# A change to a kernel

A Trainium2 kernel in raw Bass. Each change is traced through the code before it is run; then its result is given, and at the end why.

## The inputs

From the reference program:

~~~python
kernel_name = 'mk_dlrm_tower_d1_rec_r8_5de726'
~~~

The reference program's inputs, by name, type and shape:

~~~text
dense_ctx: float32 [1024, 16]
ids: int32 [1024, 32]
tbl_0: float32 [125000, 64]
tbl_1: float32 [125000, 64]
tbl_2: float32 [12500, 64]
tbl_3: float32 [1250, 64]
tbl_4: float32 [1000, 64]
tbl_5: float32 [1000, 64]
tbl_6: float32 [12500, 64]
tbl_7: float32 [1000, 64]
tbl_8: float32 [1250, 64]
tbl_9: float32 [1250, 64]
tbl_10: float32 [125000, 64]
tbl_11: float32 [12500, 64]
tbl_12: float32 [1250, 64]
tbl_13: float32 [1000, 64]
tbl_14: float32 [12500, 64]
tbl_15: float32 [1250, 64]
tbl_16: float32 [1250, 64]
tbl_17: float32 [1250, 64]
tbl_18: float32 [1000, 64]
tbl_19: float32 [1250, 64]
tbl_20: float32 [1250, 64]
tbl_21: float32 [1250, 64]
tbl_22: float32 [1250, 64]
tbl_23: float32 [1000, 64]
tbl_24: float32 [1000, 64]
tbl_25: float32 [1000, 64]
tbl_26: float32 [1250, 64]
tbl_27: float32 [12500, 64]
tbl_28: float32 [12500, 64]
tbl_29: float32 [1250, 64]
tbl_30: float32 [12500, 64]
tbl_31: float32 [1250, 64]
W_top1: float32 [512, 512]
b_top1: float32 [512]
W_top2: float32 [512, 256]
b_top2: float32 [256]
W_top3: float32 [256, 1]
L0_rec_kernel: float32 [64, 496, 64]
~~~

## The kernel

This version passes the check below. Lines that stand in the diff are not repeated here, as marked.

~~~python
# ... lines 1 to 111 stand in the diff
            return ctx.enter_context(nc.sbuf_tensor(name, shape, dt))
        def pb(name, shape):
            return ctx.enter_context(nc.psum_tensor(name, shape, F32))
        def sem(name):
            return ctx.enter_context(nc.semaphore(name))
        ids_sb = sb("ids_sb", [P, TILES, FIELDS], I32)
        ident_sb = sb("ident_sb", [P, P])
# ... lines 119 to 498 stand in the diff
        "b2": get["b_top2"].reshape(MT2, P).T,
        "w3": get["W_top3"].reshape(MT2, P).T,
        "ident": np.eye(P, dtype=np.float32),
        "selector": selector,
    }
    arrays |= {f"tbl_{f}": get[f"tbl_{f}"] for f in range(FIELDS)}
    arrays = {f"in_{name}": np.ascontiguousarray(a) for name, a in arrays.items()}
    nc = bacc.Bacc("TRN2", target_bir_lowering=False, num_devices=1)
    aps = {name[3:]: nc.dram_tensor(name, a.shape, mybir.dt.from_np(a.dtype), kind="ExternalInput").ap()
           for name, a in arrays.items()}
    y = nc.dram_tensor("out_y", (BATCH, 1), F32, kind="ExternalOutput").ap()
    tables = [aps.pop(f"tbl_{f}") for f in range(FIELDS)]
    interaction_tower(nc, tables=tables, y=y, **aps)
    r = run_bass_kernel_spmd(nc, [arrays], core_ids=[0])
    return r.results[0]["out_y"]
~~~

## The check

Each version is built for the chip and then run in the instruction-level simulator with its race detector on. The run must end, and the outputs must be finite and agree with the reference within bounds. A version can fail by a data race, a semaphore race, a deadlock, NaN or inf, wrong values, a read of memory that it has not written, or a refusal by the build. The simulator fills memory that was never written with NaN and refuses most reads of bytes that still belong to an earlier tile.

## Change 1, to the kernel above

~~~diff
--- before.py
+++ after.py
@@ -1,111 +1,56 @@
 from contextlib import ExitStack
-from functools import cache
 import numpy as np
 import concourse.bass as bass
 from concourse import mybir
 F32 = mybir.dt.float32
-F32R = mybir.dt.float32r
 I32 = mybir.dt.int32
 ALU = mybir.AluOpType
 ACT = mybir.ActivationFunctionType
 P = 128
 BATCH, FIELDS, EMBED, DENSE = 1024, 32, 64, 16
 HIDDEN1, HIDDEN2 = 512, 256
-HALVES = 2
-HB = BATCH // HALVES
-SUBS = HB // P
+CHUNK = 256
+CHUNKS = BATCH // CHUNK
+SUBS = CHUNK // P
 TILES = BATCH // P
 COUPLES = FIELDS // 2
-NCOUPLE = HALVES * COUPLES
-MIXED = 2
-def block_list():
-    blocks = []
-    for m in range(COUPLES):
-        even, odd = 2 * m, 2 * m + 1
-        whole = m - m % 2
-        blocks += [(even, 2 * c, 2 * c + 1, c, m) for c in range(whole)]
-        if m % 2:
-            blocks.append((even, even - 2, odd - 2, m - 1, m))
-            blocks.append((even - 2, odd, odd - 2, COUPLES + 1, m))
-        blocks += [(odd, 2 * c, 2 * c + 1, c, m) for c in range(whole)]
-        if m % 2:
-            blocks.append((odd, even, odd - 2, COUPLES, m))
-    return blocks
-BLOCKS = block_list()
-NBLK = len(BLOCKS)
-QUAD = 4
-QUADS = NBLK // QUAD
-NPASS = HALVES * QUADS
-GROUP_QUADS = P // (2 * QUAD)
-GROUPS = -(-QUADS // GROUP_QUADS)
-SEL_WIDTH = 2 * GROUP_QUADS - 2 + 32
+QUADS = FIELDS // 4
+NQUAD = CHUNKS * QUADS
 MT1, MT2 = HIDDEN1 // P, HIDDEN2 // P
-K_RING, S_RING, E_RING, G_RING, Y_RING, B_RING = 3, 5, 5, 4, 6, 3
-LOAD_AHEAD, HI_AHEAD, LO_AHEAD = 6, 3, 2
-REDUCED = 2
-CHUNK_QUADS = 3
-LOADS = [(h * QUADS + first, min(CHUNK_QUADS, QUADS - first)) for h in range(HALVES)
-         for first in range(0, QUADS, CHUNK_QUADS)]
-LOAD_OF = [(n, x - first) for n, (first, count) in enumerate(LOADS) for x in range(first, first + count)]
-NEEDED = [next((b for b, block in enumerate(BLOCKS) if block[4] == m), 0) for m in range(COUPLES)]
-NEEDED_TO = [max(b for b, block in enumerate(BLOCKS) if block[0] // 2 == m) + 1 for m in range(COUPLES)]
-DIRECT = 5
-GATHERED_FIRST, GATHER_FROM, GATHER_EVERY = 11, 17, (3.75, 3.75)
-TRANSPOSE_AFTER = 5
-SPLIT_AHEAD, SPLIT_APART = 3, 2
-@cache
-def split_wish(n):
-    h, m = divmod(n, COUPLES)
-    at = h * QUADS + NEEDED[m] // QUAD - (0 if n < DIRECT else SPLIT_AHEAD)
-    return min(at, split_wish(n + 1) - SPLIT_APART) if GATHERED_FIRST <= n < NCOUPLE - 1 else at
-@cache
-def split_pass(n):
-    at = [split_wish(n), split_pass(n - 1) if n else 0]
-    if n >= E_RING:
-        ph, pm = divmod(n - E_RING, COUPLES)
-        at.append((ph * NBLK + NEEDED_TO[pm] - 1) // QUAD + 1)
-    return max(at)
-POOL_SHARE = [(0, 0), (17, 5), (18, 3), (56, 4), (96, 6), (104, 9)]
-def gather_pass(n):
-    late = max(n - COUPLES, 0)
-    pace = int(GATHER_FROM + GATHER_EVERY[0] * (n - late - GATHERED_FIRST) + GATHER_EVERY[1] * late)
-    return max(pace if n >= GATHERED_FIRST else 0, transpose_pass(n - G_RING) + 1 if n >= G_RING else 0)
-@cache
-def transpose_pass(n):
-    return max(min(gather_pass(n) + TRANSPOSE_AFTER, split_pass(n)) if n >= GATHERED_FIRST else split_pass(n),
-               transpose_pass(n - 1) if n else 0)
-GATHERED_AT, TRANSPOSED_AT, SPLIT_AT = ([[n for n in range(NCOUPLE) if at(n) == x] for x in range(NPASS)]
-                                        for at in (gather_pass, transpose_pass, split_pass))
-MIXES = [(h, m) for h in range(HALVES) for m in range(1, COUPLES, 2)]
-MIX_AHEAD = 3
-def mixed_done(h, m):
-    return h * NBLK + NEEDED[m - 1] if m > 1 else 0
-def mix_pass(h, m):
-    first = next(b for b, block in enumerate(BLOCKS) if block[3] >= COUPLES and block[4] == m)
-    at = [h * QUADS + first // QUAD - MIX_AHEAD, transpose_pass(h * COUPLES + m)]
-    if mixed_done(h, m):
-        at.append((mixed_done(h, m) - 1) // QUAD + 1)
-    return max(at)
-def moved_count(n):
-    return sum(k >= DIRECT for k in range(n % E_RING, n + 1, E_RING))
-def lo_by_pool(x):
-    share = [s for first, s in POOL_SHARE if first <= x][-1]
-    return (x + 1) * share // 10 > x * share // 10
-def lo_count(x, pool):
-    return sum(lo_by_pool(k) == pool for k in range(x + 1))
-def prepared_at(x, ahead):
-    return range(0 if x == 0 else x + ahead, min(x + ahead + 1, NPASS))
-FILLED = [(h * QUADS + min(GROUP_QUADS * (g + 1), QUADS) - 1, h, g) for h in range(HALVES) for g in range(GROUPS)]
+W = 2 * CHUNK
+def unit_list():
+    units = []
+    for k in range(QUADS):
+        units.append((k, None, None))
+        for m in (2 * k, 2 * k + 1):
+            units += [(k, m, 2 * cp) for cp in range(k)]
+    return units
+UNITS = unit_list()
+NU = len(UNITS)
+NUNIT = CHUNKS * NU
+FIRST_OF = [k * k for k in range(QUADS)]
+BIL_RING, PROD_RING, IN_RING, GATHER_RING = 3, 10, 2, 6
+BATCH_UNITS = 4
+BATCHES = NUNIT // BATCH_UNITS
+GROUP_BATCHES = 8
+GROUPS = 2
+REDUCE_LAG = 2
+SEL_WIDTH = 30 + 32
+K_DMA = 8
+def z_row(slot):
+    s = slot % 64
+    return slot // 64, 32 * (s % 4) + 2 * (s // 4)
 def pair_index(i, j):
     return i * (2 * FIELDS - i - 1) // 2 + j - i - 1
-def z_row(b, s):
-    g, r = divmod(b, GROUP_QUADS * QUAD)
-    return g, 32 * (r % QUAD) + 2 * (r // QUAD) + s
-FREE_ROWS = [(GROUPS - 1, 32 * c + 2 * (QUADS % GROUP_QUADS), 32 - 2 * (QUADS % GROUP_QUADS)) for c in range(QUAD)]
-PIECES = [("l1", n) for n in range(MT1)] + [("l2", n) for n in range(MT2)] + [("l3", 0)]
-HEAD_PASSES = [6, 8, 10, 12, 14, 16, 18]
-HEAD_AT = {QUADS + at: i for i, at in enumerate(HEAD_PASSES)}
-def interaction_tower(nc, ids, tables, dense_rows, k_blocks, w1, b1, w2, b2, w3, ident, selector, y):
+def transpose_unit(n):
+    q, k = divmod(n, QUADS)
+    first = q * NU + FIRST_OF[k]
+    return max(first - 3, 0) if n else 0
+TRANSPOSED_AT = [[n for n in range(NQUAD) if transpose_unit(n) == u] for u in range(NUNIT)]
+PIECES = ["l1a", "l1b", "l2", "l3"]
+PIECE_UNITS = [6, 10, 14, 18]
+HEAD_AT = {(q + 1) * NU + u: (q, i) for q in range(CHUNKS - 1) for i, u in enumerate(PIECE_UNITS)}
+def interaction_tower(nc, ids, tables, dense_rows, k_all, w1, b1, w2, b2, w3, ident, selector, y):
     ctx = ExitStack()
     with ctx:
         def sb(name, shape, dt=F32):
@@ -119,380 +64,301 @@
         sel_sb = sb("sel_sb", [P, SEL_WIDTH])
         b1_sb = sb("b1_sb", [P, MT1])
         b2_sb = sb("b2_sb", [P, MT2])
-        w1_sb = sb("w1_sb", [P, GROUPS, HIDDEN1])
+        w1_sb = sb("w1_sb", [P, 2 * GROUPS, HIDDEN1])
         w2_sb = sb("w2_sb", [P, MT1, HIDDEN2])
         w3_sb = sb("w3_sb", [P, MT2])
-        gathered = sb("gathered", [P, G_RING, SUBS, P])
-        k_raw = sb("k_raw", [P, K_RING, CHUNK_QUADS, QUAD * P])
-        k_hi = sb("k_hi", [P, S_RING, QUAD * P], F32R)
-        k_lo = sb("k_lo", [P, S_RING, QUAD * P], F32R)
-        emb = sb("emb", [P, HALVES, COUPLES + MIXED, HB])
-        split = sb("split", [P, E_RING, 2, HB], F32R)
-        couple_hi = sb("couple_hi", [P, 2, HB], F32R)
-        couple_lo = sb("couple_lo", [P, 2, HB], F32R)
-        prod = sb("prod", [P, Y_RING, 2, HB])
-        z_sb = sb("z_sb", [P, GROUPS, HB])
-        h1_sb = sb("h1_sb", [P, MT1, HB])
-        h2_sb = sb("h2_sb", [P, MT2, HB])
+        k_sb = sb("k_sb", [P, 2 * NU, P])
+        gathered = sb("gathered", [P, GATHER_RING, SUBS, 2 * P])
+        emb = sb("emb", [P, 2, COUPLES, CHUNK])
+        prod = sb("prod", [P, PROD_RING, 2, W])
+        inner = sb("inner", [P, IN_RING, W])
+        z_sb = sb("z_sb", [P, GROUPS, W])
+        h1_sb = sb("h1_sb", [P, MT1, CHUNK])
+        h2_sb = sb("h2_sb", [P, MT2, CHUNK])
         y_sb = sb("y_sb", [P, TILES])
-        bil = [pb(f"bil{i}", [P, 2, HB]) for i in range(B_RING)]
-        z_ps = pb("z_ps", [P, HB])
-        side_ps = pb("side_ps", [P, HB])
-        bil_banks = [bil[i // 2][:, i % 2, :] for i in range(2 * B_RING)]
+        bil = [pb(f"bil{i}", [P, 2, W]) for i in range(BIL_RING)]
+        z_ps = pb("z_ps", [P, W])
+        side_ps = pb("side_ps", [P, W])
         ids_loaded = sem("ids_loaded")
         consts_loaded = sem("consts_loaded")
         head_loaded = sem("head_loaded")
-        couple_gathered = [sem(f"couple_gathered{i}") for i in range(G_RING)]
-        k_loaded = [sem(f"k_loaded{i}") for i in range(K_RING)]
-        couple_transposed = sem("couple_transposed")
+        k_loaded = [sem(f"k_loaded{k}") for k in range(QUADS)]
+        quad_gathered = [sem(f"quad_gathered{i}") for i in range(GATHER_RING)]
+        quad_transposed = sem("quad_transposed")
         emb_kept = sem("emb_kept")
-        couple_hi_ready = sem("couple_hi_ready")
-        emb_hi = sem("emb_hi")
-        mixed_kept = sem("mixed_kept")
-        emb_lo = sem("emb_lo")
-        emb_moved = [sem(f"emb_moved{i}") for i in range(E_RING)]
-        k_hi_ready = sem("k_hi_ready")
-        k_lo_by_dve = sem("k_lo_by_dve")
-        k_lo_by_pool = sem("k_lo_by_pool")
-        block_done = sem("block_done")
-        duo_multiplied = sem("duo_multiplied")
-        pass_reduced = sem("pass_reduced")
+        unit_done = sem("unit_done")
+        unit_multiplied = sem("unit_multiplied")
+        batch_reduced = sem("batch_reduced")
+        inner_cleared = sem("inner_cleared")
+        dense_placed = [sem(f"dense_placed{i}") for i in range(IN_RING)]
         z_copied = sem("z_copied")
-        dense_placed = sem("dense_placed")
         head_done = sem("head_done")
         head_kept = sem("head_kept")
         y_stored = sem("y_stored")
         block = ctx.enter_context(nc.Block())
+        def batch_of(unit):
+            return unit // BATCH_UNITS
+        def inner_unit(n):
+            q, k = divmod(n, QUADS)
+            return q * NU + FIRST_OF[k]
         @block.sync
         def _(sp):
             sp.dma_start(ids_sb[:, :, :], ids.rearrange("(p t) f -> p t f", p=P)).then_inc(ids_loaded, 16)
-            def load_weights(n):
-                if n >= K_RING:
-                    last = sum(LOADS[n - K_RING]) - 1
-                    sp.wait_ge(k_hi_ready, last + 1)
-                    sp.wait_ge(k_lo_by_dve, lo_count(last, False))
-                    if lo_count(last, True):
-                        sp.wait_ge(k_lo_by_pool, lo_count(last, True))
-                first, count = LOADS[n]
-                width = QUAD * P
-                src = k_blocks[:, first % QUADS * width:(first % QUADS + count) * width]
-                for d in range(2):
-                    dst = k_raw[d * EMBED:(d + 1) * EMBED, n % K_RING, 0:count, :].rearrange("p q n -> p (q n)")
-                    sp.dma_start(dst, src).then_inc(k_loaded[n % K_RING], 16)
-            def move_lo(n):
-                sp.wait_ge(emb_lo, n + 1)
-                sp.dma_start(split[EMBED:P, n % E_RING, 0, :].bitcast(F32), couple_lo[0:EMBED, n % 2, :].bitcast(F32))\
-                  .then_inc(emb_moved[n % E_RING], 16)
-                sp.dma_start(split[0:EMBED, n % E_RING, 1, :].bitcast(F32), couple_lo[EMBED:P, n % 2, :].bitcast(F32))\
-                  .then_inc(emb_moved[n % E_RING], 16)
-            def place_dense(h):
-                sp.wait_ge(z_copied, (h + 1) * GROUPS)
-                f = 0
-                for g, row, rows in FREE_ROWS:
-                    sp.dma_start(z_sb[row:row + rows, g, :], dense_rows[f:f + rows, h * HB:(h + 1) * HB])\
-                      .then_inc(dense_placed, 16)
-                    f += rows
-            load_weights(0)
+            def load_k(k):
+                for first in range(2 * k * k, 2 * (k + 1) * (k + 1), K_DMA):
+                    last = min(first + K_DMA, 2 * (k + 1) * (k + 1))
+                    sp.dma_start(k_sb[:, first:last, :].rearrange("p n h -> p (n h)"),
+                                 k_all[:, first * P:last * P]).then_inc(k_loaded[k], 16)
+            def place_dense(n):
+                q, k = divmod(n, QUADS)
+                if n < IN_RING:
+                    sp.wait_ge(inner_cleared, 1)
+                else:
+                    sp.wait_ge(batch_reduced, batch_of(inner_unit(n - IN_RING)) + 1)
+                for s in range(2):
+                    sp.dma_start(inner[s * EMBED:s * EMBED + 1, n % IN_RING, CHUNK:W],
+                                 dense_rows[2 * k + s:2 * k + s + 1, q * CHUNK:(q + 1) * CHUNK])\
+                      .then_inc(dense_placed[n % IN_RING], 16)
+            load_k(0)
             sp.dma_start(ident_sb[:, :], ident).then_inc(consts_loaded, 16)
             sp.dma_start(sel_sb[:, :], selector).then_inc(consts_loaded, 16)
-            load_weights(1)
-            load_weights(2)
+            for n in range(IN_RING):
+                place_dense(n)
+            for k in range(1, 4):
+                load_k(k)
+            for k in range(4, QUADS):
+                sp.wait_ge(emb_kept, k - 3)
+                load_k(k)
             sp.dma_start(w1_sb[:, :, :], w1.rearrange("(g p) n -> p g n", p=P)).then_inc(head_loaded, 16)
             sp.dma_start(w2_sb[:, :, :], w2.rearrange("(g p) n -> p g n", p=P)).then_inc(head_loaded, 16)
             sp.dma_start(w3_sb[:, :], w3).then_inc(head_loaded, 16)
             sp.dma_start(b1_sb[:, :], b1).then_inc(head_loaded, 16)
             sp.dma_start(b2_sb[:, :], b2).then_inc(head_loaded, 16)
-            for x in range(NPASS):
-                for n in SPLIT_AT[x]:
-                    if n >= DIRECT:
-                        move_lo(n)
-                if x == QUADS + 1:
-                    place_dense(0)
-                for n, (first, _) in enumerate(LOADS):
-                    if n >= K_RING and first - LOAD_AHEAD == x:
-                        load_weights(n)
-            place_dense(HALVES - 1)
-            sp.wait_ge(head_kept, HALVES * len(PIECES))
+            for n in range(IN_RING, NQUAD):
+                place_dense(n)
+            sp.wait_ge(head_kept, CHUNKS * (MT1 + MT2 + 1))
             sp.dma_start(y.rearrange("(p t) o -> p (t o)", p=P), y_sb[:, :]).then_inc(y_stored, 16)
             sp.wait_ge(y_stored, 16)
         @block.gpsimd
         def _(pool):
-            def gather_couple(n):
-                h, m = divmod(n, COUPLES)
-                if n >= G_RING:
-                    pool.wait_ge(couple_transposed, n - G_RING + 1)
-                for s in range(2):
+            pool.wait_ge(ids_loaded, 16)
+            for n in range(NQUAD):
+                q, k = divmod(n, QUADS)
+                if n >= GATHER_RING:
+                    pool.wait_ge(quad_transposed, n - GATHER_RING + 1)
+                for f in range(4):
                     for t in range(SUBS):
-                        f = 2 * m + s
+                        field = 4 * k + f
                         pool.indirect_dma_start(
-                            gathered[:, n % G_RING, t, s * EMBED:(s + 1) * EMBED], None, tables[f],
-                            bass.IndirectOffsetOnAxis(ap=ids_sb[:, h * SUBS + t, f:f + 1], axis=0),
-                        ).then_inc(couple_gathered[n % G_RING], 16)
-            def split_lo(s):
-                load, at = LOAD_OF[s]
-                pool.wait_ge(k_hi_ready, s + 1)
-                pool.tensor_tensor(k_lo[:, s % S_RING, :], k_raw[:, load % K_RING, at, :],
-                                   k_hi[:, s % S_RING, :].bitcast(F32), ALU.subtract).then_inc(k_lo_by_pool, 1)
-            pool.wait_ge(ids_loaded, 16)
-            for x in range(NPASS):
-                for n in GATHERED_AT[x]:
-                    gather_couple(n)
-                for s in prepared_at(x, LO_AHEAD):
-                    if lo_by_pool(s):
-                        split_lo(s)
+                            gathered[:, n % GATHER_RING, t, f * EMBED:(f + 1) * EMBED], None, tables[field],
+                            bass.IndirectOffsetOnAxis(ap=ids_sb[:, q * SUBS + t, field:field + 1], axis=0),
+                        ).then_inc(quad_gathered[n % GATHER_RING], 16)
         @block.scalar
         def _(act):
-            def split_hi(s):
-                load, at = LOAD_OF[s]
-                act.wait_ge(k_loaded[load % K_RING], 32 * (load // K_RING + 1))
-                if s >= S_RING:
-                    act.wait_ge(block_done, QUAD * (s - S_RING + 1))
-                act.activation(k_hi[:, s % S_RING, :], k_raw[:, load % K_RING, at, :], ACT.Copy)\
-                   .then_inc(k_hi_ready, 1)
-            def keep_couple(n):
-                act.wait_ge(couple_transposed, n + 1)
-                act.activation(emb[:, n // COUPLES, n % COUPLES, :], side_ps[:, :], ACT.Copy).then_inc(emb_kept, 1)
-            def split_couple_hi(n):
-                h, m = divmod(n, COUPLES)
-                act.wait_ge(emb_kept, n + 1)
-                if n >= DIRECT:
-                    act.wait_ge(emb_lo, n - 1)
-                    act.activation(couple_hi[:, n % 2, :], emb[:, h, m, :], ACT.Copy).then_inc(couple_hi_ready, 1)
-                if n >= E_RING:
-                    ph, pm = divmod(n - E_RING, COUPLES)
-                    act.wait_ge(block_done, ph * NBLK + NEEDED_TO[pm])
-                act.activation(split[0:EMBED, n % E_RING, 0, :], emb[0:EMBED, h, m, :], ACT.Copy)
-                act.activation(split[EMBED:P, n % E_RING, 1, :], emb[EMBED:P, h, m, :], ACT.Copy).then_inc(emb_hi, 1)
-            def mix(h, m):
-                if mixed_done(h, m):
-                    act.wait_ge(duo_multiplied, (mixed_done(h, m) + 1) // 2)
-                act.wait_ge(emb_kept, h * COUPLES + m + 1)
-                for i in range(MIXED):
-                    act.activation(emb[0:EMBED, h, COUPLES + i, :], emb[i * EMBED:(i + 1) * EMBED, h, m, :], ACT.Copy)
-                for i in range(MIXED):
-                    last = act.activation(emb[EMBED:P, h, COUPLES + i, :], emb[EMBED:P, h, m - 1, :], ACT.Copy)
-                last.then_inc(mixed_kept, 1)
-            def copy_z(i):
-                last, h, g = FILLED[i]
-                act.wait_ge(pass_reduced, last + 1)
-                if h:
-                    act.wait_ge(head_done, (h - 1) * len(PIECES) + MT1)
+            def keep_quad(n):
+                q, k = divmod(n, QUADS)
+                act.wait_ge(quad_transposed, n + 1)
+                if q >= 2:
+                    act.wait_ge(unit_multiplied, (q - 1) * NU)
+                act.activation(emb[:, q % 2, 2 * k:2 * k + 2, :].rearrange("p c b -> p (c b)"), side_ps[:, :],
+                               ACT.Copy).then_inc(emb_kept, 1)
+            def copy_z(q, g):
+                act.wait_ge(batch_reduced, (q * GROUPS + g + 1) * GROUP_BATCHES)
+                if q:
+                    act.wait_ge(head_done, (q - 1) * len(PIECES) + 2)
                 act.activation(z_sb[:, g, :], z_ps[:, :], ACT.Copy).then_inc(z_copied, 1)
-            def keep_head(h, i, bank):
-                act.wait_ge(head_done, h * len(PIECES) + i + 1)
-                layer, n = PIECES[i]
-                if layer == "l1":
-                    out = act.activation(h1_sb[:, n, :], bank, ACT.Relu, bias=b1_sb[:, n:n + 1])
-                elif layer == "l2":
-                    out = act.activation(h2_sb[:, n, :], bank, ACT.Relu, bias=b2_sb[:, n:n + 1])
-                else:
-                    out = act.activation(y_sb[:, h * SUBS:(h + 1) * SUBS], bank[:, 0:SUBS], ACT.Copy)
-                out.then_inc(head_kept, 1)
-            for x in range(NPASS):
-                if x == 0:
-                    for s in prepared_at(x, HI_AHEAD):
-                        split_hi(s)
-                for n in sorted({*TRANSPOSED_AT[x], *SPLIT_AT[x]}):
-                    if n in TRANSPOSED_AT[x]:
-                        keep_couple(n)
-                    if n in SPLIT_AT[x]:
-                        split_couple_hi(n)
-                for h, m in MIXES:
-                    if mix_pass(h, m) == x:
-                        mix(h, m)
-                if x > 0:
-                    for s in prepared_at(x, HI_AHEAD):
-                        split_hi(s)
-                for i, (last, _, _) in enumerate(FILLED):
-                    if last + 1 == x:
-                        copy_z(i)
-                if x == QUADS:
-                    act.wait_ge(head_loaded, 16 * 5)
-                if x in HEAD_AT:
-                    keep_head(0, HEAD_AT[x], side_ps[:, :])
-            copy_z(len(FILLED) - 1)
+            def keep_head(q, i, banks):
+                act.wait_ge(head_done, q * len(PIECES) + i + 1)
+                if PIECES[i] in ("l1a", "l1b"):
+                    for j in range(2):
+                        n = 2 * i + j
+                        act.activation(h1_sb[:, n, :], banks[:, j * CHUNK:(j + 1) * CHUNK], ACT.Relu,
+                                       bias=b1_sb[:, n:n + 1]).then_inc(head_kept, 1)
+                elif PIECES[i] == "l2":
+                    for n in range(MT2):
+                        act.activation(h2_sb[:, n, :], banks[:, n * CHUNK:(n + 1) * CHUNK], ACT.Relu,
+                                       bias=b2_sb[:, n:n + 1]).then_inc(head_kept, 1)
+                else:
+                    act.activation(y_sb[:, q * SUBS:(q + 1) * SUBS], banks[:, 0:SUBS], ACT.Copy).then_inc(head_kept, 1)
+            act.wait_ge(head_loaded, 16 * 5)
+            for u in range(NUNIT):
+                for n in TRANSPOSED_AT[u]:
+                    keep_quad(n)
+                if u in HEAD_AT:
+                    keep_head(*HEAD_AT[u], side_ps)
+                done = u - REDUCE_LAG
+                if done >= 0 and (done + 1) % (BATCH_UNITS * GROUP_BATCHES) == 0:
+                    copy_z(done // NU, done % NU // (BATCH_UNITS * GROUP_BATCHES))
+            copy_z(CHUNKS - 1, GROUPS - 1)
             for i in range(len(PIECES)):
-                keep_head(HALVES - 1, i, bil_banks[i % len(bil_banks)])
+                keep_head(CHUNKS - 1, i, bil[i % BIL_RING][:, 0, :])
         @block.vector
         def _(dve):
-            def split_lo(s):
-                load, at = LOAD_OF[s]
-                dve.wait_ge(k_hi_ready, s + 1)
-                dve.tensor_tensor(k_lo[:, s % S_RING, :], k_raw[:, load % K_RING, at, :],
-                                  k_hi[:, s % S_RING, :].bitcast(F32), ALU.subtract).then_inc(k_lo_by_dve, 1)
-            def split_couple(n):
-                h, m = divmod(n, COUPLES)
-                dve.wait_ge(emb_hi, n + 1)
-                dve.tensor_tensor(split[EMBED:P, n % E_RING, 0, :], emb[0:EMBED, h, m, :],
-                                  split[0:EMBED, n % E_RING, 0, :].bitcast(F32), ALU.subtract)
-                dve.tensor_tensor(split[0:EMBED, n % E_RING, 1, :], emb[EMBED:P, h, m, :],
-                                  split[EMBED:P, n % E_RING, 1, :].bitcast(F32), ALU.subtract).then_inc(emb_lo, 1)
-            def split_couple_for_dma(n):
-                h, m = divmod(n, COUPLES)
-                dve.wait_ge(couple_hi_ready, n - DIRECT + 1)
-                if moved_count(n - 2):
-                    dve.wait_ge(emb_moved[(n - 2) % E_RING], 32 * moved_count(n - 2))
-                dve.tensor_tensor(couple_lo[:, n % 2, :], emb[:, h, m, :],
-                                  couple_hi[:, n % 2, :].bitcast(F32), ALU.subtract).then_inc(emb_lo, 1)
-            def multiply(d):
-                h, b = divmod(2 * d, NBLK)
-                (_, _, _, ta, _), (_, _, _, tb, last_couple) = BLOCKS[b:b + 2]
-                dve.wait_ge(block_done, 2 * d + 2)
-                if d >= Y_RING:
-                    dve.wait_ge(pass_reduced, (d - Y_RING) // 2 + 1)
-                dve.wait_ge(emb_kept, h * COUPLES + last_couple + 1)
-                if max(ta, tb) >= COUPLES:
-                    mixed = [block[4] for block in BLOCKS[b:b + 2] if block[3] >= COUPLES][-1]
-                    dve.wait_ge(mixed_kept, (h * COUPLES + mixed + 1) // 2)
-                out, duo = prod[:, d % Y_RING, :, :], bil[d % B_RING]
-                if tb > ta:
-                    dve.tensor_tensor(out, duo[:, :, :], emb[:, h, ta:tb + 1:tb - ta, :], ALU.mult)\
-                       .then_inc(duo_multiplied, 1)
-                else:
-                    dve.tensor_tensor(out[:, 0, :], duo[:, 0, :], emb[:, h, ta, :], ALU.mult)
-                    dve.tensor_tensor(out[:, 1, :], duo[:, 1, :], emb[:, h, tb, :], ALU.mult)\
-                       .then_inc(duo_multiplied, 1)
-            for x in range(NPASS):
-                for s in prepared_at(x, LO_AHEAD):
-                    if x == 0 and not lo_by_pool(s):
-                        split_lo(s)
-                for n in SPLIT_AT[x]:
-                    if n < DIRECT:
-                        split_couple(n)
-                multiply(2 * x)
-                for s in prepared_at(x, LO_AHEAD):
-                    if x > 0 and not lo_by_pool(s):
-                        split_lo(s)
-                multiply(2 * x + 1)
-                for n in SPLIT_AT[x]:
-                    if n >= DIRECT:
-                        split_couple_for_dma(n)
+            dve.memset(inner[:, :, :], 0.0).then_inc(inner_cleared, 1)
+            for u in range(NUNIT):
+                q, (k, m, c) = u // NU, UNITS[u % NU]
+                x_y, out, e = bil[u % BIL_RING], prod[:, u % PROD_RING, :, :], emb[:, q % 2, :, :]
+                dve.wait_ge(unit_done, u + 1)
+                if u >= PROD_RING:
+                    dve.wait_ge(batch_reduced, batch_of(u - PROD_RING) + 1)
+                if m is None:
+                    n = q * QUADS + k
+                    a, b = 2 * k, 2 * k + 1
+                    if n >= IN_RING:
+                        dve.wait_ge(batch_reduced, batch_of(inner_unit(n - IN_RING)) + 1)
+                    dve.tensor_tensor(out[:, 0, :].rearrange("p (j b) -> p j b", j=2), x_y[:, :, 0:CHUNK],
+                                      e[:, a:a + 1, :].to_broadcast([P, 2, CHUNK]), ALU.mult)
+                    dve.tensor_tensor(inner[EMBED:P, n % IN_RING, 0:CHUNK], x_y[EMBED:P, 0, CHUNK:W],
+                                      e[EMBED:P, b, :], ALU.mult)
+                    dve.tensor_tensor(inner[0:EMBED, n % IN_RING, 0:CHUNK], x_y[0:EMBED, 1, CHUNK:W],
+                                      e[0:EMBED, a, :], ALU.mult).then_inc(unit_multiplied, 1)
+                else:
+                    both = e[:, c:c + 2, :].rearrange("p c b -> p (c b)").unsqueeze(1)
+                    dve.tensor_tensor(out, x_y[:, :, :], both.to_broadcast([P, 2, W]), ALU.mult)\
+                       .then_inc(unit_multiplied, 1)
         @block.tensor
         def _(pe):
-            def transpose_couple(x, n):
-                pe.wait_ge(couple_gathered[n % G_RING], 16 * 2 * SUBS * (n // G_RING + 1))
+            def transpose_quad(u, n):
+                pe.wait_ge(quad_gathered[n % GATHER_RING], 16 * 4 * SUBS * (n // GATHER_RING + 1))
                 if n:
                     pe.wait_ge(emb_kept, n)
-                tiles = sum(at < x for at in HEAD_AT)
-                if tiles:
-                    pe.wait_ge(head_kept, tiles)
-                for t in range(SUBS):
-                    last = pe.transpose(side_ps[:, t * P:(t + 1) * P], gathered[:, n % G_RING, t, :], ident_sb[:, :])
-                last.then_inc(couple_transposed, 1)
-            def wait_moving(n):
-                if n < DIRECT:
-                    pe.wait_ge(emb_lo, n + 1)
-                else:
-                    pe.wait_ge(emb_hi, n + 1)
-                    pe.wait_ge(emb_moved[n % E_RING], 32 * moved_count(n))
-            def bilinear(x, c):
-                b = QUAD * x + c
-                h, hb = divmod(b, NBLK)
-                j = BLOCKS[hb][0]
-                n = h * COUPLES + j // 2
-                if c == 0:
-                    if lo_by_pool(x):
-                        pe.wait_ge(k_lo_by_pool, lo_count(x, True))
-                    else:
-                        pe.wait_ge(k_lo_by_dve, lo_count(x, False))
-                if hb == 0 or BLOCKS[hb - 1][0] // 2 != j // 2:
-                    wait_moving(n)
-                if b % 2 == 0 and b >= 2 * B_RING:
-                    pe.wait_ge(duo_multiplied, b // 2 - B_RING + 1)
-                out, moving = bil[b // 2 % B_RING][:, b % 2, :], split[:, n % E_RING, j % 2, :]
-                cols = slice(c * P, (c + 1) * P)
-                pe.matmul(out, k_hi[:, x % S_RING, cols], moving, start=True, stop=False)
-                pe.matmul(out, k_lo[:, x % S_RING, cols], moving, start=False, stop=True).then_inc(block_done, 1)
-            def reduce_pass(x):
-                h, q = divmod(x, QUADS)
-                group, k = divmod(q, GROUP_QUADS)
-                pe.wait_ge(duo_multiplied, 2 * x + 2)
-                if k == 0 and x:
-                    pe.wait_ge(z_copied, h * GROUPS + group)
-                for c in range(QUAD):
-                    last = pe.matmul(z_ps[32 * c:32 * (c + 1), :], sel_sb[:, SEL_WIDTH - 32 - 2 * k:SEL_WIDTH - 2 * k],
-                                     prod[:, (2 * x + c // 2) % Y_RING, c % 2, :],
-                                     start=k == 0, stop=k == GROUP_QUADS - 1 or q == QUADS - 1,
-                                     tile_position=(0, 32 * c))
-                last.then_inc(pass_reduced, 1)
-            def head(h, i, bank):
-                layer, n = PIECES[i]
-                pe.wait_ge(head_kept, h * len(PIECES) + i)
-                if layer == "l1":
-                    pe.wait_ge(dense_placed, 16 * len(FREE_ROWS) * (h + 1))
-                    for g in range(GROUPS):
-                        last = pe.matmul(bank, w1_sb[:, g, n * P:(n + 1) * P], z_sb[:, g, :],
-                                         start=g == 0, stop=g == GROUPS - 1)
-                elif layer == "l2":
-                    for g in range(MT1):
-                        last = pe.matmul(bank, w2_sb[:, g, n * P:(n + 1) * P], h1_sb[:, g, :],
-                                         start=g == 0, stop=g == MT1 - 1)
-                else:
-                    outputs(bank)
-                    return
+                pieces = kept_before(u)
+                if pieces:
+                    pe.wait_ge(head_kept, pieces)
+                for c in range(2):
+                    for t in range(SUBS):
+                        last = pe.transpose(side_ps[:, c * CHUNK + t * P:c * CHUNK + (t + 1) * P],
+                                            gathered[:, n % GATHER_RING, t, c * P:(c + 1) * P], ident_sb[:, :])
+                last.then_inc(quad_transposed, 1)
+            def kept_count(q, i):
+                return q * (MT1 + MT2 + 1) + [0, 2, 4, 6][i]
+            def kept_before(u):
+                at = [HEAD_AT[v] for v in HEAD_AT if v < u]
+                return max((kept_count(q, i) + (1 if PIECES[i] == "l3" else 2) for q, i in at), default=0)
+            def bilinear(u):
+                q, (k, m, c) = u // NU, UNITS[u % NU]
+                if u % NU == FIRST_OF[k]:
+                    if q == 0:
+                        pe.wait_ge(k_loaded[k], 16 * -(-(4 * k + 2) // K_DMA))
+                    pe.wait_ge(emb_kept, q * QUADS + k + 1)
+                if u >= BIL_RING:
+                    pe.wait_ge(unit_multiplied, u - BIL_RING + 1)
+                out, e = bil[u % BIL_RING], emb[:, q % 2, :, :]
+                for i in range(2):
+                    n = 2 * (u % NU) + i
+                    for s in range(2):
+                        rows = slice(s * EMBED, (s + 1) * EMBED)
+                        if m is not None:
+                            j = m
+                        elif i == 0:
+                            j = 2 * k + 1
+                        else:
+                            j = 2 * k + 1 if s == 0 else 2 * k
+                        last = pe.matmul(out[:, s, i * CHUNK:(i + 1) * CHUNK], k_sb[rows, n, :], e[rows, j, :],
+                                         start=True, stop=True)
+                last.then_inc(unit_done, 1)
+            def reduce_batch(b):
+                pe.wait_ge(unit_multiplied, (b + 1) * BATCH_UNITS)
+                if b and b % GROUP_BATCHES == 0:
+                    pe.wait_ge(z_copied, b // GROUP_BATCHES)
+                for u in range(b * BATCH_UNITS, (b + 1) * BATCH_UNITS):
+                    q, (k, m, _) = u // NU, UNITS[u % NU]
+                    for i in range(2):
+                        slot = 2 * (u % NU) + i
+                        _, row = z_row(slot)
+                        col, r = row // 32, row % 32
+                        moving = prod[:, u % PROD_RING, i, :]
+                        if m is None and i == 1:
+                            n = q * QUADS + k
+                            pe.wait_ge(dense_placed[n % IN_RING], 32 * (n // IN_RING + 1))
+                            moving = inner[:, n % IN_RING, :]
+                        last = pe.matmul(z_ps[32 * col:32 * (col + 1), :], sel_sb[:, 30 - r:62 - r], moving,
+                                         start=r == 0, stop=r == 30, tile_position=(0, 32 * col))
+                last.then_inc(batch_reduced, 1)
+            def z_rows(g):
+                return z_sb[:, g // 2, (g % 2) * CHUNK:(g % 2 + 1) * CHUNK]
+            def head(q, i, bank):
+                done = q * (MT1 + MT2 + 1)
+                if PIECES[i] in ("l1a", "l1b"):
+                    pe.wait_ge(z_copied, (q + 1) * GROUPS)
+                    for j in range(2):
+                        n = 2 * i + j
+                        for g in range(2 * GROUPS):
+                            last = pe.matmul(bank[:, j * CHUNK:(j + 1) * CHUNK], w1_sb[:, g, n * P:(n + 1) * P],
+                                             z_rows(g), start=g == 0, stop=g == 2 * GROUPS - 1)
+                elif PIECES[i] == "l2":
+                    pe.wait_ge(head_kept, done + MT1)
+                    for n in range(MT2):
+                        for g in range(MT1):
+                            last = pe.matmul(bank[:, n * CHUNK:(n + 1) * CHUNK], w2_sb[:, g, n * P:(n + 1) * P],
+                                             h1_sb[:, g, :], start=g == 0, stop=g == MT1 - 1)
+                else:
+                    pe.wait_ge(head_kept, done + MT1 + MT2)
+                    for t in range(SUBS):
+                        for g in range(MT2):
+                            last = pe.matmul(bank[:, t:t + 1], h2_sb[:, g, t * P:(t + 1) * P], w3_sb[:, g:g + 1],
+                                             start=g == 0, stop=g == MT2 - 1)
                 last.then_inc(head_done, 1)
-            def outputs(bank):
-                for t in range(SUBS):
-                    for g in range(MT2):
-                        last = pe.matmul(bank[:, t:t + 1], h2_sb[:, g, t * P:(t + 1) * P], w3_sb[:, g:g + 1],
-                                         start=g == 0, stop=g == MT2 - 1)
-                last.then_inc(head_done, 1)
+            def side_head(u):
+                q, i = HEAD_AT[u]
+                if u == min(HEAD_AT):
+                    pe.wait_ge(head_loaded, 16 * 5)
+                quads = sum(len(TRANSPOSED_AT[v]) for v in range(u + 1))
+                pe.wait_ge(emb_kept, quads)
+                if kept_before(u):
+                    pe.wait_ge(head_kept, kept_before(u))
+                head(q, i, side_ps)
             pe.wait_ge(consts_loaded, 32)
-            for x in range(NPASS):
-                for n in TRANSPOSED_AT[x]:
-                    transpose_couple(x, n)
-                for c in range(QUAD):
-                    bilinear(x, c)
-                if x and x % REDUCED == 0:
-                    for multiplied in range(x - REDUCED, x):
-                        reduce_pass(multiplied)
-                if x == QUADS:
-                    pe.wait_ge(head_loaded, 16 * 5)
-                if x in HEAD_AT:
-                    pe.wait_ge(emb_kept, sum(len(couples) for couples in TRANSPOSED_AT[:x + 1]))
-                    head(0, HEAD_AT[x], side_ps[:, :])
-            for multiplied in range(NPASS - REDUCED, NPASS):
-                reduce_pass(multiplied)
-            pe.wait_ge(duo_multiplied, 2 * NPASS)
-            done = (HALVES - 1) * len(PIECES)
-            for g in range(GROUPS):
-                pe.wait_ge(z_copied, (HALVES - 1) * GROUPS + g + 1)
-                if g == GROUPS - 1:
-                    pe.wait_ge(dense_placed, 16 * len(FREE_ROWS) * HALVES)
-                for n in range(MT1):
-                    last = pe.matmul(bil_banks[n], w1_sb[:, g, n * P:(n + 1) * P], z_sb[:, g, :],
-                                     start=g == 0, stop=g == GROUPS - 1)
-                    if g == GROUPS - 1:
-                        last.then_inc(head_done, 1)
-            for n in range(MT2):
-                for g in range(MT1):
-                    pe.wait_ge(head_kept, done + g + 1)
-                    last = pe.matmul(bil_banks[MT1 + n], w2_sb[:, g, n * P:(n + 1) * P], h1_sb[:, g, :],
-                                     start=g == 0, stop=g == MT1 - 1)
-                last.then_inc(head_done, 1)
-            pe.wait_ge(head_kept, done + MT1 + MT2)
-            outputs(bil_banks[0])
+            for u in range(NUNIT):
+                for n in TRANSPOSED_AT[u]:
+                    transpose_quad(u, n)
+                bilinear(u)
+                done = u - REDUCE_LAG
+                if done >= 0 and (done + 1) % BATCH_UNITS == 0:
+                    reduce_batch(batch_of(done))
+                if u in HEAD_AT:
+                    side_head(u)
+            reduce_batch(BATCHES - 1)
+            pe.wait_ge(unit_multiplied, NUNIT)
+            for i in range(len(PIECES)):
+                head(CHUNKS - 1, i, bil[i % BIL_RING][:, 0, :])
 def kernel(**inputs):
     import concourse.bacc as bacc
     from concourse.bass_utils import run_bass_kernel_spmd
     get = {k: np.asarray(v) for k, v in inputs.items()}
     k = get["L0_rec_kernel"]
-    k_blocks = np.empty((EMBED, NBLK, 2, EMBED), k.dtype)
-    order = np.full((GROUPS, P), -1, np.int64)
-    for b, (j, above, below, _, _) in enumerate(BLOCKS):
-        for s, i in enumerate((above, below)):
-            pair = pair_index(min(i, j), max(i, j))
-            k_blocks[:, b, s] = k[:, pair] if i < j else k[:, pair].T
-            order[z_row(b, s)] = pair
-    order[order < 0] = FIELDS * (FIELDS - 1) // 2 + np.arange(DENSE)
+    k_all = np.zeros((2, EMBED, 2 * NU, 2, EMBED), k.dtype)
+    order = np.full((2 * GROUPS, P), -1, np.int64)
+    def place(entry, half, side, j, i):
+        pair = pair_index(min(i, j), max(i, j))
+        k_all[half, :, entry, side] = k[:, pair] if i < j else k[:, pair].T
+        return pair
+    for u, (quad, m, c) in enumerate(UNITS):
+        for n in range(2):
+            for half in range(2):
+                if m is not None:
+                    group, row = z_row(2 * u + half)
+                    for side in range(2):
+                        order[2 * group + n, row + side] = place(2 * u + n, half, side, 2 * m + half,
+                                                                 2 * (c + n) + side)
+                elif n == 0:
+                    group, row = z_row(2 * u)
+                    for side in range(2):
+                        order[2 * group + half, row + side] = place(2 * u, half, side, 4 * quad + 2 + half,
+                                                                    4 * quad + side)
+                else:
+                    group, row = z_row(2 * u + 1)
+                    j, i, side = (4 * quad + 2, 4 * quad + 3, 1) if half == 0 else (4 * quad + 1, 4 * quad, 0)
+                    order[2 * group, row + side] = place(2 * u + 1, half, side, j, i)
+                    order[2 * group + 1, row + half] = FIELDS * (FIELDS - 1) // 2 + 2 * quad + half
     selector = np.zeros((P, SEL_WIDTH), np.float32)
     for s in range(2):
-        selector[s * EMBED:(s + 1) * EMBED, SEL_WIDTH - 32 + s] = 1.0
+        selector[s * EMBED:(s + 1) * EMBED, 30 + s] = 1.0
     dense = get["dense_ctx"].reshape(P, TILES, DENSE).transpose(2, 1, 0).reshape(DENSE, BATCH)
     arrays = {
         "ids": get["ids"],
         "dense_rows": dense,
-        "k_blocks": k_blocks.reshape(EMBED, -1),
+        "k_all": k_all.reshape(P, -1),
         "w1": get["W_top1"][order.ravel()],
         "b1": get["b_top1"].reshape(MT1, P).T,
         "w2": get["W_top2"],
~~~

### Trace

1. The hunks in order:
 - Constants and schedule: float32r and `cache` go. The batch splits into `CHUNKS = 4` of 256, with `QUADS = 8`, `NQUAD = 32`, `W = 512` and new `UNITS`, `FIRST_OF`, `z_row`, `TRANSPOSED_AT`, `HEAD_AT`.
 - Buffers: `k_sb` (resident), `gathered` ring 6, `emb` by chunk parity, `prod` ring 10, `inner` ring 2, wider `w1_sb`, narrower `h1_sb`/`h2_sb`; PSUM `bil` x3, `z_ps`, `side_ps`.
 - Semaphores: `k_loaded[8]`, `quad_gathered[6]`, `quad_transposed`, `unit_done`, `unit_multiplied`, `batch_reduced`, `inner_cleared`, `dense_placed[2]`. The split and low-part semaphores go, with all their waits.
 - SP: `load_k`, `place_dense`, head loads, later dense rows, output.
 - Pool: a plain gather loop, with no tensor work.
 - ACT: a `head_loaded` wait ahead of its loop, then `keep_quad`, `copy_z`, `keep_head`.
 - DVE: a memset of `inner`, then one multiply per unit.
 - PE: quad transposes, half-array bilinear matmuls, batch reductions, head pieces.
 - Host: new layout for `k_all` and `order`.

2. Schedule numbers. Quad k adds 1 + 2k units, so `NU = 64` and `FIRST_OF[k] = k*k` is the sum before k. `NUNIT = 256` and `BATCHES = 64`. Slots 0..127 give group 0 or 1 and row 32*(s%4) + 2*(s//4), with r running 0..30 inside each 32-row strip. `sel_sb[:, 30 - r:62 - r]` spans columns 0..61 of the 62. `order` has 4*128 = 512 entries, matching 496 pairs + 16 dense rows. The layout is consistent.

3. Space, in KiB per partition: `k_sb` 64, `gathered` 12, `emb` 32, `prod` 40, `inner` 4, `z_sb` 4, `h1_sb` 4, `h2_sb` 2, `w1_sb` 8, `w2_sb` 4, ids 1, small ones about 1. That is about 176, far from 208. PSUM takes 3*2 + 1 + 1 = 8 banks, exactly what exists.

4. Could the half-array matmuls collide in PSUM? `out[:, s, i * CHUNK:(i + 1) * CHUNK]` with `rows = slice(s * EMBED, ...)` puts rows 0..63 in bank s=0 and rows 64..127 in bank s=1. The Trainium skill's page on PSUM warns of two different row tiles writing one bank; here each row half keeps its own bank within a unit. Reuse of a ring slot waits on `unit_multiplied, u - BIL_RING + 1`. For each matmul both operands start on the same partition, 0 or 64. That closes for the bilinear part.

5. DVE operands: each multiply has one PSUM input (`x_y`) and one SBUF input (`e`), so the one-PSUM-input limit holds. The `inner` pieces use partitions 64..127 and 0..63 on all three operands. The shapes agree: [P,2,256] for the first, [64,256] for the inner pieces, [P,2,512] for the ordinary units.

6. Gather counts: each quad issues 4*2 = 8 DMAs, 128 increments. PE waits `16 * 4 * SUBS * (n // GATHER_RING + 1)` = 128 for n=0. Quad 6 reuses slot 0 after `quad_transposed >= 1`, so two rounds never mix on one semaphore. `load_k(k)` moves 4k+2 entries in ceil((4k+2)/8) DMAs, the same count that `bilinear` waits for.

7. Startup order on SP. After ids, `load_k(0)`, ident and selector, it runs `place_dense(0)` and `place_dense(1)`, each with `sp.wait_ge(inner_cleared, 1)`. Does DVE reach its increment freely? Its first instruction is `dve.memset(inner[:, :, :], 0.0).then_inc(inner_cleared, 1)`, with no wait before it. So SP proceeds and issues `load_k(1)` to `load_k(3)`.

8. SP then runs `for k in range(4, QUADS): sp.wait_ge(emb_kept, k - 3); load_k(k)`. For k=4 it needs `emb_kept >= 1`. Only after k=7, which needs `emb_kept >= 4`, does it issue the five loads with `.then_inc(head_loaded, 16)`. Who increments `emb_kept`? The only writer is `keep_quad` on ACT, through `ACT.Copy).then_inc(emb_kept, 1)`.

9. ACT's stream: the definitions emit nothing, and the first emitted line is `act.wait_ge(head_loaded, 16 * 5)`, ahead of `for u in range(NUNIT)`. `keep_quad(0)` stands in trip u=0, behind that wait. `head_loaded` is written only by the five SP DMAs of step 8. At startup:
 - ACT: at `head_loaded >= 80`, value 0.
 - SP: at `emb_kept >= 1`, value 0.
 Neither can move first. Could another queue issue the head loads? The Pool body holds only indirect gathers, and PE and DVE issue no DMA. Could ACT pass its wait and run the copy? The Trainium skill's architecture page gives each engine one instruction stream and program counter, with ScalarE's queue strict FIFO, so `keep_quad` cannot overtake. The old code had this wait inside the loop at `x == QUADS`, and its SP issued the head loads with no `emb_kept` wait in front. The cycle is closed by the new pair of lines.

10. Where the others stand. PE passes `consts_loaded >= 32`, since both DMAs are issued before any SP stall. It waits `quad_gathered[0] >= 128` and transposes quad 0 into `side_ps`. `transpose_unit(1)` = max(1 - 3, 0) = 0, so quad 1 is also transposed in trip 0 and waits `emb_kept >= 1`; PE stops there. DVE stops at `unit_done >= 1`. Pool gathers quads 0..5, then needs `quad_transposed >= 1`, which quad 0 supplies, then stops at quad 7 for 2. All five streams are at rest.

11. Does anything fail before that rest? The accesses reached include the disjoint `k_sb` loads for k=0..3 and the `inner` memset followed, behind its semaphore, by dense rows at partitions 0 and 64. There are also the gathers into separate ring slots (slot 0 refilled after its transpose) and four fp32 transposes into `side_ps` from gathered data and the loaded identity. PE's reads are covered by full counts, and only those transposes write PSUM. No race, unwritten read or NaN appears there.

12. Later places, briefly. `keep_quad` for q>=2 waits `unit_multiplied >= (q-1)*NU`, the last unit of chunk q-2, which covers the reuse of `emb` parity. `copy_z` waits `head_done, (q - 1) * len(PIECES) + 2`, after both first-layer pieces have read `z_sb`. `prod` reuse waits `batch_of(u - PROD_RING) + 1`; at u=10 that is batch 0, reduced by PE after unit 5, before unit 10. These look sound but are never reached.

13. Weighing: one fault was found, and it holds on every schedule because it depends only on program order in the two streams. The SP head loads stand behind `emb_kept >= 4`, and the first `emb_kept` stands behind the head loads. No build refusal or earlier race was found to come before it. The forecast is a hang near the start, with no output written.

Verdict before the run: it deadlocks (chance of passing: 3 in 100).

### Result

The version deadlocked.

~~~text
DeadlockException: Deadlock detected!
simulate(): machine quiescent with 21 timeline(s) still parked — deadlock:
  core 0 I-1133: parked on SemWait { wait: SyncWait { sync_type: semaphore, id: 119, ant_name: Some("unit_done"), wait_mode: sem_ge_imm, wait_value: Some(1), wait_reg: None }, receive_overhead_ns: 7 }
  core 0 I-1994: parked on SemWait { wait: SyncWait { sync_type: semaphore, id: 118, ant_name: Some("emb_kept"), wait_mode: sem_ge_imm, wait_value: Some(1), wait_reg: None }, receive_overhead_ns: 29 }
[cut]
~~~

## Trying a fix

Step 9 found this fault. The shown `emb_kept` wait for 1 and DVE's `unit_done` wait for 1 are the rest states of step 10; the list is cut, so the `head_loaded` wait for 80 is not shown. ACT must take that wait after its early copies, just before the first `keep_head`.

~~~diff
--- before.py
+++ after.py
@@ -181,9 +181,10 @@
                 else:
                     act.activation(y_sb[:, q * SUBS:(q + 1) * SUBS], banks[:, 0:SUBS], ACT.Copy).then_inc(head_kept, 1)
-            act.wait_ge(head_loaded, 16 * 5)
             for u in range(NUNIT):
                 for n in TRANSPOSED_AT[u]:
                     keep_quad(n)
                 if u in HEAD_AT:
+                    if u == min(HEAD_AT):
+                        act.wait_ge(head_loaded, 16 * 5)
                     keep_head(*HEAD_AT[u], side_ps)
                 done = u - REDUCE_LAG
~~~

The first ACT wait on head weights moves to trip 70. SP needs `emb_kept >= 4`, supplied in trip 6, before PE needs the third dense row pair in trip 9. The bias reads stay covered and no count or space changes. Ring, `side_ps` and `z_copied` waits recount without a cycle. The main remaining risk is the memset of `inner` followed by DVE writes with only queue order, or another fault beyond the old stop. Chance of passing: 83 in 100.

The patched version failed with a data race.

~~~text
RaceCondition: Single-core race (core 0)
WRITE(inner) without proper synchronization with prior op WRITE(inner) which is DVE instruction #1, but this WRITE is only synchronized with DVE instructions through #0.
Prior Instruction I-1131 : DVE Memset out=[dt.float32@inner_set:[[1024, 128], [1, 1024]]] mode=Const constant=0  update:S[inner_cleared]++1
Current Instruction I-1134 : DVE TensorTensor out=[dt.float32@inner_set+65536:[[1024, 64], [1, 256]]] in=[dt.float32@bil0_set+65792:[[1024, 64], [1, 256]], dt.float32@emb_set+524544:[[8192, 64], [1, 256]]] op=AluOpType.mult 
~~~

### A second try, on top of the first

The first try's fault is gone: the run passed the startup hang and shows a second fault which that hang hid. The message names two DVE writes of `inner`. The prior one is the memset, 1024 columns over 128 partitions, which gives `inner_cleared` its one increment. The current one is unit 0's multiply into `inner[EMBED:P, n % IN_RING, 0:CHUNK]`, 64 partitions by 256 columns. DVE reaches it after only `unit_done >= 1`; with n = 0 both ring waits are skipped, and nothing behind `unit_done` waited on the memset. Only SP waits on `inner_cleared`. The change's memset line set this off; steps 10 and 11 miss it. DVE must wait for its own increment once, which also covers n = 1. Later reuse is ordered by `batch_reduced`.

~~~diff
--- before.py
+++ after.py
@@ -197,4 +197,5 @@
         def _(dve):
             dve.memset(inner[:, :, :], 0.0).then_inc(inner_cleared, 1)
+            dve.wait_ge(inner_cleared, 1)
             for u in range(NUNIT):
                 q, (k, m, c) = u // NU, UNITS[u % NU]
~~~

The added wait follows the memset that satisfies it, so it cannot hang, and every later DVE write of `inner` then comes after the completed memset. `inner_cleared` still reaches only 1, and SP waits as before. Rewrites of `prod`, `emb`, `z_sb`, `h1_sb` and the PSUM tensors were recounted: each follows a semaphore chain through PE. An unseen fault in later trips, or wrong values, is the remaining risk. Chance of passing: 87 in 100.

The patched version passed the check.

The last run confirms that both waits together let the kernel pass; the hang hunk was also tested alone, the memset wait was not, and the patched version was not run on a chip. The patch cures the faults. It keeps the change and gives up only the overlap of the memset with DVE's start; the wait could stand just before unit 0's first `inner` multiply. "steps 10 and 11 miss it" is false: they cover only what is reached before the hang.

## Why change 1 failed

The first rule comes from the code: a wait placed ahead of the only instruction that can, through another queue, satisfy it never ends. Before the change, the first kept tile did not stand behind the head loads, so the two queues had no cycle.

The second rule is the check's: two DVE writes of the same SBUF bytes need an order made by a wait or an explicit drain, although one queue issues both. The old kernel had no `inner` and no memset; its ring rewrites followed semaphores raised after the earlier use.

A chip would hang as well on the first fault. The skill gives each engine its own instruction stream, synchronised only through semaphores, and names an unsatisfiable set of waits as a cause of hangs.

The trace in hindsight. The forecast of a hang was right. Step 9 decided it, with step 8 supplying the SP half, and step 10's rest positions agree with the result. Three details that decide nothing are wrong. Step 1 calls `w1_sb` wider, but the old `GROUPS` was 4 (62 quads in groups of 16), the same as `2 * GROUPS` now. Step 1 also gives DVE one multiply per unit, while a unit with `m is None` has three. Step 9 takes the strict FIFO of ScalarE's queue from the architecture page; it stands on the PSUM page. Step 11 holds for what is reached before the rest. A second fault lay just past it, at DVE's unit 0: step 5 checks the partitions and shapes of the `inner` multiplies but not their order after the memset, and step 12 does not list that pair. The patched version ran through the reuse waits of step 12 and passed. No deciding step rested on left-out lines.

To carry over. When a change adds a semaphore wait in front of DMA issues on one queue and moves the consumer's wait for those DMAs to the head of another engine's stream, follow both streams from their first instruction and check that the increments which the two waits count do not each stand behind the other wait. Then trace past the hang: where DVE clears an SBUF buffer, its next write of those bytes must follow an explicit drain after the clear, or a wait that covers the clear, directly or through another queue.
